# A change to a kernel

A Trainium2 kernel in raw Bass. Each change is traced through the code before it is run; then its result is given, and at the end why.

## The inputs

The reference program's inputs, by name, type and shape:

~~~text
x: float32 [2, 512, 128]
ctx_1024: float32 [2, 77, 128]
g_xattn: float32 [4]
g_ffn: float32 [4]
L0_xattn_Wq: float32 [128, 128]
L0_xattn_Wk: float32 [128, 128]
L0_xattn_Wv: float32 [128, 128]
L0_xattn_Wp: float32 [128, 128]
L0_xattn_focusing_factor: float32 []
L0_ffn_norm_weight: float32 [128]
L0_ffn_router_weight: float32 [16, 128]
L0_ffn_router_bias: float32 [16]
L0_ffn_fc1_weight: float32 [16, 512, 128]
L0_ffn_fc1_bias: float32 [16, 512]
L0_ffn_fc2_weight: float32 [16, 128, 512]
L0_ffn_fc2_bias: float32 [16, 128]
L1_xattn_Wq: float32 [128, 128]
L1_xattn_Wk: float32 [128, 128]
L1_xattn_Wv: float32 [128, 128]
L1_xattn_Wo: float32 [128, 128]
L1_xattn_pre_g: float32 [128]
L1_xattn_pre_b: float32 [128]
L1_xattn_ln_g: float32 [128]
L1_xattn_ln_b: float32 [128]
L1_ffn_Wq: float32 [128, 128]
L1_ffn_bq: float32 [128]
L1_ffn_Wk: float32 [128, 128]
L1_ffn_bk: float32 [128]
L1_ffn_Wv: float32 [128, 128]
L1_ffn_bv: float32 [128]
L1_ffn_Wo: float32 [128, 128]
L1_ffn_bo: float32 [128]
L1_ffn_Wg: float32 [128, 8]
L1_ffn_bg: float32 [8]
L1_ffn_W1: float32 [8, 128, 512]
L1_ffn_b1: float32 [8, 512]
L1_ffn_W2: float32 [8, 512, 128]
L1_ffn_b2: float32 [8, 128]
L1_ffn_g1: float32 [128]
L1_ffn_be1: float32 [128]
L1_ffn_g2: float32 [128]
L1_ffn_be2: float32 [128]
L2_xattn_W_q: float32 [128, 128]
L2_xattn_W_k: float32 [128, 128]
L2_xattn_W_v: float32 [128, 128]
L2_xattn_W_o: float32 [128, 128]
L2_xattn_b_o: float32 [128]
L2_ffn_router_w: float32 [128, 9]
L2_ffn_router_b: float32 [9]
L2_ffn_w1: float32 [8, 128, 512]
L2_ffn_w2: float32 [8, 512, 128]
L3_xattn_ln_gamma: float32 [128]
L3_xattn_ln_beta: float32 [128]
L3_xattn_w_q: float32 [128, 1024]
L3_xattn_w_kv: float32 [128, 2048]
L3_xattn_w_out: float32 [1024, 128]
L3_xattn_b_out: float32 [128]
L3_xattn_gate: float32 [1]
L3_ffn_w_router: float32 [128, 8]
L3_ffn_w1: float32 [8, 128, 512]
L3_ffn_b1: float32 [8, 512]
L3_ffn_w2: float32 [8, 512, 128]
L3_ffn_b2: float32 [8, 128]
~~~

## The kernel

This version passes the check below. Parts that the changes do not touch are left out, as marked.

~~~python
from contextlib import ExitStack
import numpy as np
import concourse.bass as bass
from concourse import mybir
F32 = mybir.dt.float32
BF16 = mybir.dt.bfloat16
ALU = mybir.AluOpType
ACT = mybir.ActivationFunctionType
AX = mybir.AxisListType
P = 128
D = 128
B = 2
N = 512
T = B * N
NT = T // P
HT = NT // B
C = 77
F = 512
FC = F // P
SLOTS = 64
E0 = 16
E = 8
PAIRS = E0 // 2
KEEP = 5
EPS = 1e-5
RING = 6
UB = 5
UW = UB * P
UK = 8 * C
CROSS_KEPT = 12000
NEG = -3.0e38
W_PARTS = [("ctxT", B * C), ("L0_WqT", D), ("L0_WkT", D), ("L0_WvT", D), ("L0_WpT", D), ("L0_routerT", E0),
# ... lines 33 to 39 left out
R_PARTS = [("g_xattn", 4), ("g_ffn", 4), ("gate", 1), ("focus", 1), ("norm_weight", D), ("ln_g", D), ("ln_b", D),
           ("bv", D), ("bo", D), ("g1", D), ("be1", D), ("g2", D), ("be2", D), ("bg", E),
           ("L2_bo", D), ("L2_router_b", E + 1), ("b_out", D)]
C_PARTS = [("ident", P), ("mask16", 16), ("mask8", 8), ("mask2", 2), ("blocks", D), ("order8", 8), ("order9", 9),
           ("cos", N), ("sin", N), ("iota", SLOTS), ("diag", T), ("pairsel", PAIRS * P)]
def columns(parts):
    at, out = 0, {}
    for name, n in parts:
        out[name] = (at, n)
        at += n
    return out, at
W_AT, W_COLS = columns(W_PARTS)
W_FIRST = W_AT["L1x_Wq"][0]
R_AT, R_COLS = columns(R_PARTS)
C_AT, C_COLS = columns(C_PARTS)
C_FIRST = C_AT["cos"][0]
def shape_constants():
    c = np.zeros((P, C_COLS), np.float32)
    def put(name, a):
        at, n = C_AT[name]
        c[0:a.shape[0], at:at + n] = a
# ... lines 61 to 66 left out
    put("order8", np.tile(7 - np.arange(8), (P, 1)))
    put("order9", np.tile(8 - np.arange(9), (P, 1)))
# ... lines 69 to 74 left out
    put("iota", np.tile(1 + np.arange(SLOTS), (P, 1)))
    slot_expert = np.arange(T) // SLOTS
    put("diag", np.tile(np.arange(E0)[:, None] == slot_expert[None], (3, 1)))
# ... lines 78 to 83 left out
def build(nc, wpack, rpack, cpack, ones_in, ctx_rows, x_in, up0, up, b_l0, b2_l1, b2_l3, scratch, out):
    with ExitStack() as ctx:
        def sb(name, shape, dt=F32):
            return ctx.enter_context(nc.sbuf_tensor(name, shape, dt))
        sems = {}
        def sem(name):
            if name not in sems:
                sems[name] = ctx.enter_context(nc.semaphore(name))
            return sems[name]
# ... lines 93 to 95 left out
        CX = sb("CX", [C, B, D])
        B0 = sb("B0", [E0, F + D + 1])
        B2 = sb("B2", [E, 2, D])
        RINGW = sb("RINGW", [P, RING, 2 * F])
        X = sb("X", [P, NT, D])
        XH = sb("XH", [P, NT, D])
        HTR = sb("HTR", [P, T])
        Y = sb("Y", [P, NT, D])
        YT = sb("YT", [P, T])
        ACC = sb("ACC", [P, NT, D])
        TG = sb("TG", [P, 9])
        ST6 = sb("ST6", [P, NT, 6])
        MV = sb("MV", [P, NT, 2])
        RS = sb("RS", [P, NT, 1])
        HALFNEG = sb("HALFNEG", [P, HT])
        REC = sb("REC", [P, 4, 8])
        NTOP = sb("NTOP", [P, 2, 8])
        CTXH = sb("CTXH", [C, B, D])
        CTXN = sb("CTXN", [P, B * C])
        OT = sb("OT", [P, N])
        GL = sb("GL", [P, NT, 16])
        GM = sb("GM", [P, NT, 16])
        GR = sb("GR", [P, NT, 16])
        GC = sb("GC", [P, NT, 16])
        GS = sb("GS", [P, NT, 16])
        G1 = sb("G1", [P, NT])
        G2 = sb("G2", [P, NT])
        COMBT = sb("COMBT", [16, T])
        TMP = sb("TMP", [P, N])
        TMP2 = sb("TMP2", [P, N])
        RK = sb("RK", [P, N])
        RG = sb("RG", [P, N])
        SM = sb("SM", [P, 64])
        BIG = sb("BIG", [P, 22528])
        PS = ctx.enter_context(nc.psum_tensor("PS", [P, 8, 512], F32))
        def w(name, a=0, b=None):
            at, n = W_AT[name]
            return Wt[:, at + a:at + (n if b is None else b)]
        def r(name, rows=P):
            at, n = R_AT[name]
            return Rt[0:rows, at:at + n]
        def c(name, rows=P):
            at, n = C_AT[name]
            return Ct[0:rows, at:at + n]
        ident = c("ident")
        big_at = [0]
        def big(rows, cols, dt=F32):
            n = cols if dt == F32 else (cols + 1) // 2
            a = BIG[0:rows, big_at[0]:big_at[0] + n]
            big_at[0] += n
            assert big_at[0] <= 22528, big_at[0]
            return a if dt == F32 else a.bitcast(dt)
        big_at[0] = 0
        KF = big(C, B * D).rearrange("p (b d) -> p b d", b=B)
        FT = [[big(rows, n) for _ in range(2)] for rows, n in ((C, B * D), (P, N), (P, N))]
        VA = big(C, B * (D + 2)).rearrange("p (b d) -> p b d", b=B)
        KVM = big(P, B * (D + 16)).rearrange("p (b d) -> p b d", b=B)
        QF = big(P, T).rearrange("p (t d) -> p t d", t=NT)
        QT = big(P, T)
        big_at[0] = 0
        LG = big(E0, T)
        LW = big(E0, T)
        CUM = big(E0, T)
        ONESR = big(E0, T)
# ... lines 160 to 162 left out
        XP = big(P, NT * 3 * D, BF16).rearrange("p (t i d) -> p t i d", t=NT, i=3)
        WP = big(P, NT * 48, BF16).rearrange("p (t i e) -> p t i e", t=NT, i=3)
        XET = YT
        GM48 = big(48, T)
        GSL = big(P, PAIRS)
        HS = XH[:, 0:HT, :].rearrange("p t d -> p (t d)")
        HST = XH[:, HT:NT, :].rearrange("p t d -> p (t d)")
        YP = big(P, PAIRS * 3 * D, BF16).rearrange("p (q i d) -> p q i d", q=PAIRS, i=3)
        def cross_buffers(at, tiles_at, k, heads, chunks):
            units = heads // 8
            big_at[0] = at
# ... lines 174 to 189 left out
        CROSS = {1: cross_buffers(16592, 0, 1, 8, 1), 2: cross_buffers(FC * N * 2, 0, 2, 16, 1),
                 3: cross_buffers(FC * N * 2, 0, 3, 16, 8)}
        big_at[0] = 0
        QS = big(75, 16 * T, BF16).rearrange("p (h t) -> p h t", h=16)
        KS = big(75, 16 * T, BF16).rearrange("p (h t) -> p h t", h=16)
        VS = big(P, NT * 16 * 32).rearrange("p (t h d) -> p t h d", t=NT, h=16)
        flat_y = Y[:, :, :].rearrange("p t d -> p (t d)")
        flat_acc = ACC[:, :, :].rearrange("p t d -> p (t d)")
        PIE = [a[:, n * 512:(n + 1) * 512].bitcast(BF16) for a in (flat_y, YT[:, :], flat_acc) for n in (0, 1)]
        PR = [a[:, n * N:(n + 1) * N] for a in (YT[:, :], flat_acc) for n in (0, 1)] + [big(P, N) for _ in range(4)]
        KR = RK[:, :]
        big_at[0] = 0
        HB = [big(P, FC * N).rearrange("p (c n) -> p c n", c=FC) for _ in range(2)]
        IDB = sb("IDB", [P, P], BF16)
        MX = [sb(f"MX{i}", [P, HT, 4]) for i in range(2)]
        MLEFT = sb("MLEFT", [P, HT, 4])
        MTS = sb("MTS", [12, 2, N], BF16)
        MT = [MTS[:, i, :] for i in range(2)]
        FS = sb("FS", [P, 3, 12])
        MPB = sb("MPB", [P, HT, 3, 4], BF16)
        def bc(ap, n, axis):
            a = ap.unsqueeze(axis)
            shape = list(a.shape)
            shape[axis] = n
            return a.to_broadcast(shape)
        def half(b):
            return slice(HT * b, HT * b + HT)
        def cols(b):
            return slice(N * b, N * b + N)
        def tiles(bank):
            return PS[:, bank, :].rearrange("p (t d) -> p t d", t=HT)
        def expert_ready(eng, n):
            eng.wait_ge(sem(f"expert_loaded{n % RING}"), 16 * (n // RING + 1))
        def inputs_ready(eng):
            for name in ("x_loaded", "consts_loaded", "weights_loaded"):
                eng.wait_ge(sem(name), 16)
            eng.wait_ge(sem("rows_loaded"), 16 * 2)
        def rest_ready(eng):
            eng.wait_ge(sem("rest_loaded"), 16 * 5)
        MOE_ORDER = [(e, 0) for e in range(6)] + [(0, 1), (1, 1), (2, 1), (6, 0), (7, 0)] + [(e, 1) for e in range(3, E)]
        BIAS_AT, PREPARE_AT, VW_AT, NEXT_AT = 4, 5, 9, 14
        HALF_DONE = MOE_ORDER.index((E - 1, 0))
        VALUES_AT = 4
        QK_BANKS = ((0, 2), (6, 0))
        def MAX_AHEAD(g, p):
            if g == 0:
                return [(1 + p // 4, (2 * p + n) % 8) for n in range(2)]
            return [(g + 2, p)] if g < 6 else []
        TURN_STEP = {1: 2, 2: 5, 3: 2}
        HALF_STEP = 13
        def second_queries(k, s, chunks):
            n = s - TURN_STEP[k] - 1
            return range(max(2 * n, 0), min(2 * n + 2, chunks)) if n < 3 else range(min(n + 3, chunks), min(n + 4, chunks))
        def query_bank(s, n):
            return 6 + n if s < 5 else 6
        class Steps:
            def __init__(self, eng, s):
                self.eng, self.s, self.n, self.told = eng, s, 0, {}
            def do(self, ins):
                ins.then_inc(self.s, 1)
                self.n += 1
                self.eng.wait_ge(self.s, self.n)
            def settle(self, name):
                self.told[name] = self.told.get(name, 0) + 1
                self.eng.wait_ge(sem(name), self.told[name])
            def mark(self, ins):
                ins.then_inc(self.s, 1)
                self.n += 1
                return self.n
            def until(self, count):
                self.eng.wait_ge(self.s, count)
        block = ctx.enter_context(nc.Block())
        @block.sync
        def _(sp):
            sp.dma_start(X[:, :, :], x_in).then_inc(sem("x_loaded"), 16)
            sp.dma_start(Ct[:, 0:C_FIRST], cpack[:, 0:C_FIRST]).then_inc(sem("consts_loaded"), 16)
            sp.dma_start(Wt[:, 0:W_FIRST], wpack[:, 0:W_FIRST]).then_inc(sem("weights_loaded"), 16)
            sp.dma_start(CX[:, :, :], ctx_rows).then_inc(sem("rows_loaded"), 16)
            sp.dma_start(Rt[:, :], rpack.to_broadcast([P, R_COLS])).then_inc(sem("rows_loaded"), 16)
            sp.dma_start(B0[:, :], b_l0).then_inc(sem("rest_loaded"), 16)
            sp.dma_start(B2[:, 0, :], b2_l1).then_inc(sem("rest_loaded"), 16)
            sp.dma_start(B2[:, 1, :], b2_l3).then_inc(sem("rest_loaded"), 16)
            sp.dma_start(Ct[:, C_FIRST:], cpack[:, C_FIRST:]).then_inc(sem("rest_loaded"), 16)
            sp.dma_start(Wt[:, W_FIRST:], wpack[:, W_FIRST:]).then_inc(sem("rest_loaded"), 16)
            def load_experts(lo, hi):
                for n in range(lo, hi):
                    if n >= RING:
                        sp.wait_ge(sem("expert_used"), n - RING + 1)
                    src = up0[n] if n < E0 else up[n - E0]
                    sp.dma_start(RINGW[:, n % RING, :], src).then_inc(sem(f"expert_loaded{n % RING}"), 16)
            load_experts(0, E0 + RING)
            sp.wait_ge(sem("qk_pieces"), 1)
            sp.dma_start(KS[72:75, :, :].rearrange("p h t -> p (h t)").bitcast(F32), ones_in).then_inc(sem("ones_stacked"), 16)
            for b in range(B):
                for which in range(2):
                    sp.wait_ge(sem("k_pieces" if b and which else "qk_pieces"), 1 if b and which else 2 * b + which + 1)
                    for j in range(3 * which, 3 * which + 3):
                        sp.dma_start(scratch[j, :, cols(b)], PIE[j][:, cols(b)]).then_inc(sem(f"spilled{b}"), 16)
                    sp.wait_ge(sem(f"spilled{b}"), 48 * (which + 1))
                    for i in range(3):
                        if which == 0:
                            src = scratch[0:3, :, cols(b)].rearrange("j (d h) t -> (j d) h t", h=16)
                            sp.dma_start(QS[24 * i:24 * i + 24, :, cols(b)], src).then_inc(sem(f"stacked{b}"), 16)
                        else:
                            src = scratch[3 + i, :, cols(b)].rearrange("(d h) t -> d h t", h=16)
                            sp.dma_start(KS[24 * i:24 * i + 24, :, cols(b)], src.unsqueeze(0).to_broadcast([3, 8, 16, N]))\
                                .then_inc(sem(f"stacked{b}"), 16)
            for g in range(8):
                sp.wait_ge(sem("max_rows"), g + 1)
                b, h0 = g // 4, 4 * (g % 4)
                sp.dma_start(QS[72:75, h0:h0 + 4, cols(b)], MT[g % 2]).then_inc(sem(f"max_stacked{g % 2}"), 16)
            load_experts(E0 + RING, E0 + 3 * E)
            for b in range(B):
                sp.wait_ge(sem("x_final"), b + 1)
                sp.dma_start(out[:, half(b), :], X[:, half(b), :]).then_inc(sem("stored"), 16)
            sp.wait_ge(sem("stored"), 16 * B)
        @block.gpsimd
        def _(pool):
            st = Steps(pool, sem("pool_step"))
            st.do(nc.gpsimd.memset(HALFNEG[:, :], -0.5))
            def inv_root(dst, var, rows=P, n=HT):
                st.do(nc.gpsimd.tensor_scalar(dst, var, EPS, None, ALU.add))
                return nc.gpsimd.tensor_tensor(dst, dst, HALFNEG[0:rows, 0:n], ALU.pow)
            norms = [0]
            def ln(b, double=False):
                norms[0] += 1
                pool.wait_ge(sem("ln_var"), norms[0])
                f, var = RS[:, half(b), 0], MV[:, half(b), 1]
                if double:
                    st.do(nc.gpsimd.tensor_scalar(f, var, 1.0 + EPS, EPS * EPS, ALU.mult, ALU.add))
                    nc.gpsimd.tensor_tensor(f, f, HALFNEG[:, 0:HT], ALU.pow).then_inc(sem("ln_rstd"), 1)
                else:
                    inv_root(f, var).then_inc(sem("ln_rstd"), 1)
            for b in range(B):
                ln(b)
            inputs_ready(pool)
            pool.wait_ge(sem("ctx_var"), 1)
            inv_root(SM[0:C, 40:42], SM[0:C, 32:36].rearrange("p (b v) -> p b v", v=2)[:, :, 1], C, B)\
                .then_inc(sem("ctx_rstd"), 1)
            for b in range(B):
                ln(b, True)
            pool.wait_ge(sem("xn_ready"), 2)
            st.do(nc.gpsimd.tensor_copy(XP[:, :, 0, :], XH[:, :, :]))
            st.do(nc.gpsimd.tensor_tensor(ACC[:, :, :], XH[:, :, :], XP[:, :, 0, :], ALU.subtract))
            st.do(nc.gpsimd.tensor_copy(XP[:, :, 1, :], ACC[:, :, :]))
            st.do(nc.gpsimd.tensor_tensor(ACC[:, :, :], ACC[:, :, :], XP[:, :, 1, :], ALU.subtract))
            nc.gpsimd.tensor_copy(XP[:, :, 2, :], ACC[:, :, :]).then_inc(sem("xp_ready"), 1)
            def cross_setup(k, heads, chunks):
                x = CROSS[k]
                for vt in x["vt"]:
                    st.do(nc.gpsimd.memset(vt, 0.0))
                for ch in range(chunks):
                    hs = slice(2 * ch, 2 * ch + 2) if chunks > 1 else slice(0, heads)
                    n = hs.stop - hs.start
                    mask = c({2: "mask2", 8: "mask8", 16: "mask16"}[n])
                    pool.wait_ge(sem(f"kv{k}_raw"), ch // 3 + 1)
                    for b in range(B):
                        ins = nc.gpsimd.tensor_tensor(x["kt"][:, b, hs, :], bc(x["raw"][0][:, ch, b, :], n, 1), bc(mask, C, 2), ALU.mult)
# ... lines 348 to 354 left out
                ins.then_inc(sem(f"kv{k}_masked"), 1)
            def cross_units(k, heads):
                x = CROSS[k]
                ln(1, k != 2)
                for u in range(NT * heads // 8):
                    pool.wait_ge(sem(f"sum{k}_ready"), u + 1)
                    s = x["sc"][u % 4][:, 0:UK].rearrange("p (h k) -> p h k", h=8)
                    nc.gpsimd.tensor_tensor(s, s, bc(REC[:, u % 4, :], C, 2), ALU.mult).then_inc(sem(f"p{k}_normed"), 1)
                    if k == 2 and u == 1:
                        ln(1)
                    if k > 1 and u == HALF_STEP - 1:
                        ln(0)
            def pads(k):
                for n, s in enumerate(CROSS[k]["sc"]):
                    ins = nc.gpsimd.memset(s[:, UK:UW], 0.0)
                ins.then_inc(sem("pads_ready"), 1)
            cross_setup(1, 8, 1)
            ln(0, True)
            pads(1)
            cross_units(1, 8)
            for n in (3, 4):
                for b in range(B):
                    ln(b)
            pool.wait_ge(sem("k_turned"), 1)
            for i in range(3):
                ins = nc.gpsimd.tensor_copy(PIE[3 + i][:, cols(1)], KR)
                if i < 2:
                    st.do(ins)
                    st.do(nc.gpsimd.tensor_tensor(KR, KR, PIE[3 + i][:, cols(1)], ALU.subtract))
            ins.then_inc(sem("k_pieces"), 1)
            for g in range(8):
                pool.wait_ge(sem("max_done"), 8 * g + 8)
                if g:
                    pool.wait_ge(sem("max_turned"), g)
                m = MX[g % 2]
                st.do(nc.gpsimd.tensor_copy(MPB[:, :, 0, :], m[:, :, :]))
                st.do(nc.gpsimd.tensor_tensor(MLEFT[:, :, :], m[:, :, :], MPB[:, :, 0, :], ALU.subtract))
                st.do(nc.gpsimd.tensor_copy(MPB[:, :, 1, :], MLEFT[:, :, :]))
                st.do(nc.gpsimd.tensor_tensor(MLEFT[:, :, :], MLEFT[:, :, :], MPB[:, :, 1, :], ALU.subtract))
                nc.gpsimd.tensor_copy(MPB[:, :, 2, :], MLEFT[:, :, :]).then_inc(sem("max_pieces"), 1)
            for b in range(B):
                ln(b)
# ... lines 397 to 408 left out
        def _(act):
# ... lines 410 to 415 left out
            def transposed(b, dst, scale=None, bias=None, bank=None):
                turns[0] += 1
                act.wait_ge(sem("tp_done"), turns[0])
                src = PS[:, 6 + b if bank is None else bank, :]
                if scale is None:
                    ins = nc.scalar.activation(dst[:, cols(b)], src, ACT.Copy)
                else:
                    ins = nc.scalar.activation(dst[:, cols(b)], src, ACT.Identity, bias=bias, scale=scale)
                ins.then_inc(sem("tr_ready"), 1)
            def cross_raw(k, r, chunks):
                x = CROSS[k]
                lo, hi = 3 * r, min(3 * r + 3, chunks)
                act.wait_ge(sem(f"kv{k}_done"), r + 1)
                for i in range(2):
                    src = PS[:, 6 + i, 0:(hi - lo) * B * C].rearrange("p (c b k) -> p c b k", c=hi - lo, b=B)
                    ins = nc.scalar.activation(x["raw"][i][:, lo:hi, :, :], src, ACT.Copy)
                ins.then_inc(sem(f"kv{k}_raw"), 1)
            def cross_vw(k, n, units):
                x = CROSS[k]
                b, u = n // units, n % units
                act.wait_ge(sem(f"vw{k}_done"), n + 1)
                nc.scalar.activation(x["vw"][:, b, u, 0:3, :], PS[:, 6, 0:3 * D].rearrange("p (i d) -> p i d", i=3), ACT.Copy)
                nc.scalar.activation(x["vw"][:, b, u, 3:5, :], PS[:, 7, 0:2 * D].rearrange("p (i d) -> p i d", i=2),
                                     ACT.Copy).then_inc(sem(f"vw{k}_ready"), 1)
            def cross_tiles(k, heads, chunks, scale, turn_in):
                x = CROSS[k]
                units = NT * heads // 8
                def q_out(j, bank):
                    act.wait_ge(sem(f"q{k}_done"), j + 1)
                    nc.scalar.activation(x["qc"][:, j // chunks, j % chunks, :], PS[:, bank, :], ACT.Copy, scale=scale)\
                        .then_inc(sem(f"q{k}_ready"), 1)
# ... lines 447 to 449 left out
                for s in range(units + 3):
# ... lines 451 to 474 left out
                    if k > 1 and s == HALF_STEP + 2:
                        transposed(0, HTR)
            def focus_ln(fi, rows, groups):
                t1, t2 = FT[fi]
                act.wait_ge(sem("focus_abs"), fi + 1)
                nc.scalar.activation(t1, t2, ACT.Ln, bias=SM[0:rows, 63:64]).then_inc(sem("focus_ln"), 1)
            def focus_exp(fi, rows, groups):
                t1, t2 = FT[fi]
                act.wait_ge(sem("focus_max"), fi + 1)
                for g in range(groups):
                    ins = nc.scalar.activation(t2[:, g * D:(g + 1) * D], t1[:, g * D:(g + 1) * D], ACT.Exp,
                                               bias=FS[0:rows, fi, 4 + g:5 + g], accum_out=FS[0:rows, fi, 8 + g:9 + g])
                ins.then_inc(sem("focus_exp"), 1)
# ... lines 488 to 503 left out
            def router_exp(k, n):
                act.wait_ge(sem("router_shifted"), k + 1)
                nc.scalar.activation(GM[:, :, 0:n], GL[:, :, 0:n], ACT.Exp).then_inc(sem("router_exp"), 1)
# ... lines 507 to 511 left out
            for n in range(2):
                act.wait_ge(sem("gathered"), n + 1)
                nc.scalar.activation(XET[:, cols(n)], PS[:, 4 + n, :], ACT.Copy).then_inc(sem("gathered_ready"), 1)
            def slots_out(q):
                act.wait_ge(sem("slots_turned"), q + 1)
                nc.scalar.activation(S0T[:, q, :], PS[:, 4 + q % 2, :].bitcast(BF16), ACT.Copy)\
                    .then_inc(sem("slots_turned_ready"), 1)
# ... lines 519 to 554 left out
            for b in range(B):
                transposed(b, YT)
                act.wait_ge(sem("l1_wo"), b + 1)
                nc.scalar.activation(ACC[:, half(b), :], tiles(b), ACT.Gelu).then_inc(sem("l1_wo_gelu"), 1)
            for b in range(B):
                transposed(b, HTR)
            def max_rows(g):
                act.wait_ge(sem("max_turned"), g + 1)
                if g >= 2:
                    act.wait_ge(sem(f"max_stacked{g % 2}"), 16 * (g // 2))
                nc.scalar.activation(MT[g % 2], PS[0:12, 7, 0:256].bitcast(BF16), ACT.Copy).then_inc(sem("max_rows"), 1)
            def heads_copy(g):
                act.wait_ge(sem("pv_done"), 4 * g + 4)
                if g:
                    act.wait_ge(sem("heads_turned"), g)
                nc.scalar.activation(OT[:, :], PS[:, 6, :], ACT.Copy).then_inc(sem("heads_copied"), 1)
# ... lines 571 to 595 left out
        def _(dve):
# ... lines 597 to 601 left out
            def ln_stats(b, src):
                h = range(HT * b, HT * b + HT)
                norms[0] += 1
                for t in h:
                    ins = v.bn_stats(ST6[:, t, :], src[:, t, :])
                st.do(ins)
                for t in h:
                    ins = v.bn_aggr(MV[:, t, :], ST6[:, t, :])
                ins.then_inc(sem("ln_var"), 1)
                st.settle("ln_var")
            def ln_apply(b, src, earlier=0):
                dve.wait_ge(sem("ln_rstd"), norms[0] - earlier)
                for t in range(HT * b, HT * b + HT):
                    ins = v.tensor_scalar(XH[:, t, :], src[:, t, :], MV[:, t, 0:1], RS[:, t, 0:1],
                                          ALU.subtract, ALU.mult)
                return ins
            def ln(b, src):
                ln_stats(b, src)
                return ln_apply(b, src)
            def gain(b, name, name2):
                st.do(v.tensor_tensor(XH[:, half(b), :], XH[:, half(b), :], bc(r(name), HT, 1), ALU.mult))
                return v.tensor_tensor(XH[:, half(b), :], XH[:, half(b), :], bc(r(name2), HT, 1), ALU.add)
            def keep_largest(dst, val, rows, groups, n, order, keep):
# ... lines 625 to 631 left out
                for s in range(1, n + 1):
                    if s < n:
                        G = (even, odd)[s % 2]
# ... lines 635 to 645 left out
                return v.scalar_tensor_tensor(out=dst, in0=R.rearrange("p i g -> p g i"), scalar=keep - 0.5, in1=val,
                                              op0=ALU.is_lt, op1=ALU.mult)
            def split3(dsts, src, left):
                st.do(v.tensor_copy(dsts[0], src))
                st.do(v.tensor_tensor(left, src, dsts[0], ALU.subtract))
                st.do(v.tensor_copy(dsts[1], left))
                st.do(v.tensor_tensor(left, left, dsts[1], ALU.subtract))
                return v.tensor_copy(dsts[2], left)
            def add_to_x(b, src, gate):
                st.do(v.scalar_tensor_tensor(out=X[:, half(b), :], in0=src, scalar=TG[:, gate:gate + 1],
                                             in1=X[:, half(b), :], op0=ALU.mult, op1=ALU.add))
# ... lines 657 to 672 left out
            st.settle("ctx_normed")
            def focus_abs(fi, src, rows, groups):
                t1, t2 = (a.rearrange("p (g d) -> p g d", g=groups) for a in FT[fi])
                st.do(v.tensor_scalar(t1, src, -0.01, None, ALU.mult))
                v.tensor_tensor(t2, src, t1, ALU.max).then_inc(sem("focus_abs"), 1)
                st.settle("focus_abs")
                dve.wait_ge(sem("focus_abs"), fi + 1)
                v.tensor_reduce(FS[0:rows, fi, 0:groups], t2, AX.X, ALU.add).then_inc(sem("focus_sum"), 1)
                st.settle("focus_sum")
            def focus_max(fi, rows, groups):
                t1 = FT[fi][0]
                dve.wait_ge(sem("focus_ln"), fi + 1)
                st.do(v.tensor_scalar(t1, t1, r("focus", rows), None, ALU.mult))
                v.tensor_reduce(FS[0:rows, fi, 4:4 + groups], t1.rearrange("p (g d) -> p g d", g=groups), AX.X, ALU.max,
                                negate=True).then_inc(sem("focus_max"), 1)
                st.settle("focus_max")
            def focus_keep(fi, dst, rows, groups):
                t2 = FT[fi][1].rearrange("p (g d) -> p g d", g=groups)
                fs = FS[0:rows, fi, :]
                dve.wait_ge(sem("focus_exp"), fi + 1)
                st.do(v.reciprocal(fs[:, 8:8 + groups], fs[:, 8:8 + groups]))
                st.do(v.tensor_scalar(fs[:, 0:groups], fs[:, 0:groups], 1.0 / D, 1e-6, ALU.mult, ALU.add))
                st.do(v.tensor_tensor(fs[:, 0:groups], fs[:, 0:groups], fs[:, 8:8 + groups], ALU.mult))
                for g in range(groups):
                    ins = v.tensor_scalar(t2[:, g, :], t2[:, g, :], fs[:, g:g + 1], None, ALU.mult)
                st.do(ins)
                flat = t2.rearrange("p g (h i) -> p (g h) i", i=8)
                return keep_largest(dst, flat, rows, groups * 16, 8, c("order8", rows), KEEP)
# ... lines 701 to 744 left out
            def router(k, n, src, bias):
# ... lines 746 to 750 left out
                st.do(v.tensor_reduce(G1[:, :], gl, AX.X, ALU.max))
                v.tensor_tensor(gl, gl, bc(G1[:, :], n, 2), ALU.subtract).then_inc(sem("router_shifted"), 1)
                st.settle("router_shifted")
                dve.wait_ge(sem("router_exp"), k + 1)
# ... lines 755 to 792 left out
            for q in range(PAIRS):
                dve.wait_ge(sem("expert_used"), 2 * q + 2)
                st.do(v.tensor_scalar(TMP[:, 0:D], PS[:, 3, 0:D], GSL[:, q:q + 1], None, ALU.mult))
                split3([YP[:, q, i, :] for i in range(3)], TMP[:, 0:D], TMP2[:, 0:D]).then_inc(sem("yp_ready"), 1)
                st.settle("yp_ready")
            def next_apply(b):
                ln_apply(b, X).then_inc(sem("xh_ready"), 1)
                st.settle("xh_ready")
            def level0_out(b):
                dve.wait_ge(sem("scattered"), b + 1)
                add_to_x(b, tiles(4 + b), 4)
                ln_stats(b, X)
            level0_out(0)
            next_apply(0)
            def cross_tiles(k, heads, tail, before):
                x = CROSS[k]
                per = heads // 8
# ... lines 810 to 892 left out
            def keep_o(t, o):
                v.tensor_copy(Y[:, t, :], o).then_inc(sem("o_read"), 1)
                st.settle("o_read")
            cross_tiles(1, 8, keep_o, [level0_out, next_apply])
            def level1_residual(b):
                dve.wait_ge(sem("l1_wo_gelu"), b + 1)
                st.do(v.tensor_tensor(Y[:, half(b), :], ACC[:, half(b), :], XH[:, half(b), :], ALU.add))
                add_to_x(b, Y[:, half(b), :], 1)
            ln_stats(1, Y)
            level1_residual(0)
            st.do(ln_apply(1, Y))
            gain(1, "ln_g", "ln_b").then_inc(sem("xh_ready"), 1)
            st.settle("xh_ready")
            ln_stats(0, X)
            st.do(v.memset(VS[:, half(0), :, :], 0.0))
            ln_apply(0, X).then_inc(sem("xh_ready"), 1)
            st.settle("xh_ready")
            dve.wait_ge(sem("xh_ready"), 6)
            level1_residual(1)
            ln_stats(1, X)
            st.do(v.memset(VS[:, half(1), :, :], 0.0))
            ln_apply(1, X).then_inc(sem("xh_ready"), 1)
            st.settle("xh_ready")
            st.do(v.memset(VS[:, :, :, 8:9], 1.0))
            for b in range(B):
                dve.wait_ge(sem("qk_done"), 2 * b + 1)
                for which in range(2):
                    n = QK_BANKS[b][which]
                    names = (("bq", "bqR"), ("bk", "bkR"))[which]
                    dve.wait_ge(sem("qk_done"), 2 * b + which + 1)
                    st.do(v.scalar_tensor_tensor(out=TMP[:, :], in0=PS[:, n, :], scalar=w(names[0]), in1=c("cos"),
                                                 op0=ALU.add, op1=ALU.mult))
                    st.do(v.scalar_tensor_tensor(out=TMP2[:, :], in0=PS[:, n + 1, :], scalar=w(names[1]), in1=c("sin"),
                                                 op0=ALU.add, op1=ALU.mult))
                    if b and which:
                        v.tensor_tensor(KR, TMP[:, :], TMP2[:, :], ALU.add).then_inc(sem("k_turned"), 1)
                        st.settle("k_turned")
                        continue
                    st.do(v.tensor_tensor(TMP[:, :], TMP[:, :], TMP2[:, :], ALU.add))
                    split3([PIE[3 * which + i][:, cols(b)] for i in range(3)], TMP[:, :], TMP2[:, :])\
                        .then_inc(sem("qk_pieces"), 1)
                    st.settle("qk_pieces")
                dve.wait_ge(sem("v_done"), b + 1)
                v.tensor_tensor(VS[:, half(b), :, 0:8], PS[:, 4 + b, :].rearrange("p (t h i) -> p t h i", t=HT, i=8),
                                bc(r("bv"), HT, 1).rearrange("p t (h i) -> p t h i", i=8), ALU.add).then_inc(sem("v_ready"), 1)
                st.settle("v_ready")
            def maximum(g, un):
                i = 8 * g + un
                dve.wait_ge(sem("max_scores"), i + 1)
                if un == 0 and g >= 2:
                    dve.wait_ge(sem("max_pieces"), g - 1)
                v.tensor_reduce(MX[g % 2][:, 2 * (un % 2):2 * (un % 2) + 2, un // 2], PS[:, 2 * (i % 2):2 * (i % 2) + 2, :], AX.X,
                                ALU.max, negate=True).then_inc(sem("max_done"), 1)
                st.settle("max_done")
            def heads_out(g):
                b, g4 = g // 4, g % 4
                dve.wait_ge(sem("heads_turned"), g + 1)
                o = PS[:, 7, :].rearrange("p (t j r) -> p t j r", t=HT, r=32)
                rec = SM[:, 16:32].rearrange("p (t h) -> p t h", t=HT)
                st.do(v.reciprocal(rec, o[:, :, :, 8]))
                v.tensor_tensor(Y[:, half(b), 32 * g4:32 * g4 + 32].rearrange("p t (j i) -> p t j i", i=8),
                                o[:, :, :, 0:8], bc(rec, 8, 3), ALU.mult).then_inc(sem("heads_ready"), 1)
                st.settle("heads_ready")
            def attention_residual(b):
                dve.wait_ge(sem("l1f_o"), b + 1)
                st.do(v.tensor_tensor(TMP[:, :].rearrange("p (t d) -> p t d", t=HT), tiles(5 * b), bc(r("bo"), HT, 1), ALU.add))
                st.do(v.tensor_tensor(Y[:, half(b), :], TMP[:, :].rearrange("p (t d) -> p t d", t=HT), XH[:, half(b), :], ALU.add))
                st.do(ln(b, Y))
                gain(b, "g1", "be1").then_inc(sem("xh_ready"), 1)
                st.settle("xh_ready")
            for un in range(8):
                maximum(0, un)
            for b in range(B):
                dve.wait_ge(sem(f"spilled{b}"), 16 * 6)
            for g in range(8):
                for p in range(8):
                    for g2, un in MAX_AHEAD(g, p):
                        maximum(g2, un)
                    if g and p == 5:
                        heads_out(g - 1)
# ... lines 973 to 976 left out
            def out_stats(b):
                ln_stats(b, ACC)
            def out_norm(b):
                st.do(ln_apply(b, ACC))
                st.do(gain(b, "g2", "be2"))
            def out_add(b):
                add_to_x(b, XH[:, half(b), :], 5)
                ln_stats(b, X)
            moe(1, 0, [out_stats, out_norm, out_add, next_apply])
            def tail2(t, o):
                v.tensor_tensor(TMP[:, 0:D], o, r("L2_bo"), ALU.add).then_inc(sem("o_read"), 1)
                st.settle("o_read")
                st.do(v.scalar_tensor_tensor(out=X[:, t, :], in0=TMP[:, 0:D], scalar=TG[:, 2:3], in1=X[:, t, :],
                                             op0=ALU.mult, op1=ALU.add))
# ... lines 991 to 994 left out
            def level2_out(b):
                add_to_x(b, ACC[:, half(b), :], 6)
                ln_stats(b, X)
            moe(2, None, [level2_out, next_apply])
            def tail3(t, o):
                v.tensor_tensor(TMP[:, 0:D], o, r("b_out"), ALU.add).then_inc(sem("o_read"), 1)
                st.settle("o_read")
                st.do(v.tensor_scalar(TMP[:, 0:D], TMP[:, 0:D], TG[:, 8:9], None, ALU.mult))
                st.do(v.scalar_tensor_tensor(out=X[:, t, :], in0=TMP[:, 0:D], scalar=TG[:, 3:4], in1=X[:, t, :],
                                             op0=ALU.mult, op1=ALU.add))
# ... lines 1005 to 1007 left out
            def finish(b):
                v.scalar_tensor_tensor(out=X[:, half(b), :], in0=ACC[:, half(b), :], scalar=TG[:, 7:8],
                                       in1=X[:, half(b), :], op0=ALU.mult, op1=ALU.add).then_inc(sem("x_final"), 1)
                st.settle("x_final")
            moe(3, 1, [finish])
            finish(1)
        @block.tensor
        def _(pe):
# ... lines 1016 to 1018 left out
            def turn(m, b, src, ready, value, bank=None):
                turns[m, b] = len(turns) + 1
                pe.wait_ge(sem(ready), value)
                for j in range(HT):
                    ins = tp(PS[:, 6 + b if bank is None else bank, j * P:(j + 1) * P], src[:, HT * b + j, :], ident)
                ins.then_inc(sem("tp_done"), 1)
            def turned(m, b):
                pe.wait_ge(sem("tr_ready"), turns[m, b])
            def tile_of(a, b, j):
                return a[:, (HT * b + j) * P:(HT * b + j + 1) * P]
            def cross_kv(k, r, chunks, wk, wv, keys):
                lo, hi = 3 * r, min(3 * r + 3, chunks)
                if r:
                    pe.wait_ge(sem(f"kv{k}_raw"), r)
                for ch in range(lo, hi):
                    at = (ch - lo) * B * C
                    mm(PS[:, 6, at:at + B * C], wk[:, ch * D:(ch + 1) * D], keys, start=True, stop=True)
                    ins = mm(PS[:, 7, at:at + B * C], wv[:, ch * D:(ch + 1) * D], w("ctxT"), start=True, stop=True)
                ins.then_inc(sem(f"kv{k}_done"), 1)
            def cross_vw(k, n, units, wo):
# ... lines 1039 to 1055 left out
                ins.then_inc(sem(f"vw{k}_done"), 1)
            def cross_tiles(k, heads, chunks, wq, tm, norms):
                x = CROSS[k]
                per = heads // 8
                units = NT * per
                def query(j, bank):
                    mm(PS[:, bank, :], wq[:, (j % chunks) * D:(j % chunks + 1) * D], HTR[:, cols(j // chunks)],
                       start=True, stop=True).then_inc(sem(f"q{k}_done"), 1)
# ... lines 1064 to 1160 left out
            for b in range(B):
                turned(3, b)
                mm(PS[0:E0, b, :], w("L0_routerT"), HTR[:, cols(b)], start=True, stop=True).then_inc(sem("l0_logits"), 1)
            pe.wait_ge(sem("l0_logits_ready"), 2)
            for t in range(NT):
# ... lines 1166 to 1195 left out
            def slots_turn(q):
                if q >= 2:
                    pe.wait_ge(sem("slots_turned_ready"), q - 1)
                for t in range(NT):
                    ins = tp(PS[:, 4 + q % 2, :].bitcast(BF16)[:, t * P:(t + 1) * P], S0[:, t, q * P:(q + 1) * P], IDB[:, :])
                ins.then_inc(sem("slots_turned"), 1)
            def hidden0(q):
                sel = c("pairsel", E0)[:, q * P:(q + 1) * P]
                mm(PS[:, q % 2, :], sel, B0[:, 0:F], start=True, stop=False)
                for j in range(2):
                    n = 2 * q + j
                    expert_ready(pe, n)
                    ins = mm(PS[64 * j:64 * j + 64, q % 2, :], XET[:, n * SLOTS:(n + 1) * SLOTS],
                             RINGW[:, n % RING, 0:F], start=False, stop=True)
                ins.then_inc(sem("l0_hidden"), 1)
# ... lines 1211 to 1247 left out
                def logits(b):
                    turned(m, b)
                    for t in range(HT * b, HT * b + HT):
                        ins = mm(PS[:, 6, t * 16:t * 16 + n], HTR[:, t * P:(t + 1) * P], router_w, start=True, stop=True)
                    return ins
                logits(0)
                def hidden(i):
                    e, b = MOE_ORDER[i]
                    g, slot = 16 * (k - 1) + i, (E0 + E * (k - 1) + e) % RING
                    if b == 0:
                        expert_ready(pe, E0 + E * (k - 1) + e)
                    for ch in range(FC):
                        if g >= 1:
                            pe.wait_ge(sem("moe_gelu"), 4 * (g - 1) + ch + 1)
                        mm(PS[:, ch, :], RINGW[:, slot, ch * P:(ch + 1) * P], HTR[:, cols(b)], start=True, stop=True)\
                            .then_inc(sem("moe_hidden"), 1)
# ... lines 1264 to 1315 left out
            for b in range(B):
                turn(6, b, XH, "xh_ready", 6 + b + 1)
                turned(6, b)
                for which, names in enumerate((("L1f_Wq", "L1f_WqR"), ("L1f_Wk", "L1f_WkR"))):
                    if b and which:
                        pe.wait_ge(sem("qk_pieces"), 1)
                    for n, name in enumerate(names):
                        ins = mm(PS[:, QK_BANKS[b][which] + n, :], w(name), HTR[:, cols(b)], start=True, stop=True)
                    ins.then_inc(sem("qk_done"), 1)
                for j in range(HT):
                    ins = mm(PS[:, 4 + b, j * D:(j + 1) * D], tile_of(HTR, b, j), w("L1f_Wv"), start=True, stop=True)
                ins.then_inc(sem("v_done"), 1)
            def max_scores(g, un):
                b = g // 4
                i = 8 * g + un
                h = 4 * (g % 4) + un // 2
                if un == 0 and g % 4 == 0:
                    pe.wait_ge(sem(f"stacked{b}"), 16 * 6)
                    pe.wait_ge(sem("k_turned"), 1)
                if i >= 2:
                    pe.wait_ge(sem("max_done"), i - 1)
                for x in range(2):
                    q0 = N * b + (2 * (un % 2) + x) * P
                    ins = mm(PS[:, 2 * (i % 2) + x, :], QS[0:72, h, q0:q0 + P], KS[0:72, h, cols(b)], start=True, stop=True)
                ins.then_inc(sem("max_scores"), 1)
            def turn_max(g):
                pe.wait_ge(sem("max_pieces"), g + 1)
                if g >= 3:
                    pe.wait_ge(sem("heads_ready"), g - 2)
                elif g:
                    pe.wait_ge(sem("max_rows"), g)
                for t in range(HT):
                    ins = tp(PS[0:12, 7, 0:256].bitcast(BF16)[:, t * P:(t + 1) * P],
                             MPB[:, t, :, :].rearrange("p i h -> p (i h)"), IDB[:, :])
                ins.then_inc(sem("max_turned"), 1)
            def attend(g, p):
                b = g // 4
                if g % 4 == 0 and p == 0:
                    pe.wait_ge(sem("v_ready"), 2)
                    pe.wait_ge(sem("ones_stacked"), 16)
                if p == 0:
                    pe.wait_ge(sem(f"max_stacked{g % 2}"), 16 * (g // 2 + 1))
                for i in (2 * p, 2 * p + 1):
                    idx = 16 * g + i
                    h = 4 * (g % 4) + i % 4
                    if idx >= 2:
# ... lines 1362 to 1365 left out
            def values(g, kt):
                b = g // 4
                pe.wait_ge(sem("probs"), 16 * g + 4 * kt + 4)
                if g and kt == 0:
                    pe.wait_ge(sem("heads_copied"), g)
                for j in range(4):
                    idx = 16 * g + 4 * kt + j
                    ins = mm(PS[32 * j:32 * j + 32, 6, :], VS[:, HT * b + kt, 4 * (g % 4) + j, :], PR[idx % 8],
                             start=(kt == 0), stop=(kt == 3))
                ins.then_inc(sem("pv_done"), 1)
            def turn_heads(g):
                pe.wait_ge(sem("heads_copied"), g + 1)
                pe.wait_ge(sem("max_rows"), min(g + 3, 8))
                if g >= 6:
                    pe.wait_ge(sem("heads_ready"), g)
                for t in range(HT):
                    ins = tp(PS[:, 7, t * P:(t + 1) * P], OT[:, t * P:(t + 1) * P], ident)
                ins.then_inc(sem("heads_turned"), 1)
            def attention_out(b):
                turned(7, b)
                for j in range(HT):
                    ins = mm(PS[:, 5 * b, j * D:(j + 1) * D], tile_of(HTR, b, j), w("L1f_Wo"), start=True, stop=True)
                ins.then_inc(sem("l1f_o"), 1)
# ... lines 1389 to 1420 left out
def kernel(**inputs):
# ... lines 1422 to 1426 left out
    def chunked(m):
        return m.reshape(-1, P, m.shape[1]).transpose(1, 0, 2).reshape(P, -1)
    def col(vec):
        return vec.reshape(-1, 1)
# ... lines 1431 to 1447 left out
    rows = {
        "g_xattn": a["g_xattn"], "g_ffn": a["g_ffn"], "gate": a["L3_xattn_gate"], "focus": a["L0_xattn_focusing_factor"].reshape(1),
        "norm_weight": a["L0_ffn_norm_weight"], "ln_g": a["L1_xattn_ln_g"], "ln_b": a["L1_xattn_ln_b"],
        "bv": a["L1_ffn_bv"], "bo": a["L1_ffn_bo"], "g1": a["L1_ffn_g1"], "be1": a["L1_ffn_be1"],
        "g2": a["L1_ffn_g2"], "be2": a["L1_ffn_be2"], "bg": a["L1_ffn_bg"], "L2_bo": a["L2_xattn_b_o"],
        "L2_router_b": a["L2_ffn_router_b"], "b_out": a["L3_xattn_b_out"],
    }
    def experts(w1, w2):
        n = w1.shape[0]
        second = w2.reshape(n, FC, P, D).transpose(0, 2, 1, 3).reshape(n, P, FC * D)
        return np.concatenate([w1, second], 2)
# ... lines 1459 to 1469 left out
        "b2_l1": a["L1_ffn_b2"], "b2_l3": a["L3_ffn_b2"],
    }
    nc = bacc.Bacc("TRN2", target_bir_lowering=False, num_devices=1)
    arrays = {n: np.ascontiguousarray(x) for n, x in arrays.items()}
    t = {n: nc.dram_tensor(n, x.shape, F32, kind="ExternalInput").ap() for n, x in arrays.items()}
    out = nc.dram_tensor("out", (P, NT, D), F32, kind="ExternalOutput").ap()
    scratch = nc.dram_tensor("scratch", (6, P, T), BF16).ap()
    build(nc, t["wpack"], t["rpack"], t["cpack"], t["ones"], t["ctx_rows"], t["x"], t["up0"], t["up"], t["b_l0"],
          t["b2_l1"], t["b2_l3"], scratch, out)
    r = run(nc, [arrays], core_ids=[0])
    return r.results[0]["out"].transpose(1, 0, 2).reshape(B, N, D)
~~~

## The check

Each version is built for the chip and then run in the instruction-level simulator with its race detector on. The run must end, and the outputs must be finite and agree with the reference within bounds. A version can fail by a data race, a semaphore race, a deadlock, NaN or inf, wrong values, a read of memory that it has not written, or a refusal by the build. The simulator fills memory that was never written with NaN and refuses most reads of bytes that still belong to an earlier tile.

## Change 1, to the kernel above

~~~diff
--- before.py
+++ after.py
@@ -193,11 +193,10 @@
         QS = big(75, 16 * T, BF16).rearrange("p (h t) -> p h t", h=16)
         KS = big(75, 16 * T, BF16).rearrange("p (h t) -> p h t", h=16)
         VS = big(P, NT * 16 * 32).rearrange("p (t h d) -> p t h d", t=NT, h=16)
-        flat_y = Y[:, :, :].rearrange("p t d -> p (t d)")
         flat_acc = ACC[:, :, :].rearrange("p t d -> p (t d)")
-        PIE = [a[:, n * 512:(n + 1) * 512].bitcast(BF16) for a in (flat_y, YT[:, :], flat_acc) for n in (0, 1)]
+        PIE = [RINGW[:, j, 0:512].bitcast(BF16) for j in range(6)]
         PR = [a[:, n * N:(n + 1) * N] for a in (YT[:, :], flat_acc) for n in (0, 1)] + [big(P, N) for _ in range(4)]
-        KR = RK[:, :]
+        TURNED = [RG[:, :], RK[:, :]]
         big_at[0] = 0
         HB = [big(P, FC * N).rearrange("p (c n) -> p c n", c=FC) for _ in range(2)]
         IDB = sb("IDB", [P, P], BF16)
@@ -277,27 +276,37 @@
                         sp.wait_ge(sem("expert_used"), n - RING + 1)
                     src = up0[n] if n < E0 else up[n - E0]
                     sp.dma_start(RINGW[:, n % RING, :], src).then_inc(sem(f"expert_loaded{n % RING}"), 16)
-            load_experts(0, E0 + RING)
-            sp.wait_ge(sem("qk_pieces"), 1)
+            load_experts(0, E0)
+            def spill(b, which, lo, hi):
+                for n in range(lo, hi):
+                    j = n % 3 if which == 0 else 3 + n // 3
+                    sp.dma_start(scratch[which, n * P:(n + 1) * P, cols(b)], PIE[j][:, cols(b)]).then_inc(sem(f"spilled{b}"), 16)
+            def stack(b, which, heads, signal):
+                rows = scratch[which].rearrange("(r h) t -> r h t", h=16)
+                for lo, hi in ((0, 64), (64, 72)):
+                    sp.dma_start((QS, KS)[which][lo:hi, heads, cols(b)], rows[lo:hi, heads, cols(b)]).then_inc(sem(signal), 16)
+            first, rest, every = slice(0, 4), slice(4, 16), slice(0, 16)
+            for which in range(2):
+                sp.wait_ge(sem("qk_pieces"), which + 1)
+                spill(0, which, 0, 9)
+            for which in range(2):
+                sp.wait_ge(sem("spilled0"), 16 * 9 * (which + 1))
+                stack(0, which, first, "stacked_first")
             sp.dma_start(KS[72:75, :, :].rearrange("p h t -> p (h t)").bitcast(F32), ones_in).then_inc(sem("ones_stacked"), 16)
-            for b in range(B):
-                for which in range(2):
-                    sp.wait_ge(sem("k_pieces" if b and which else "qk_pieces"), 1 if b and which else 2 * b + which + 1)
-                    for j in range(3 * which, 3 * which + 3):
-                        sp.dma_start(scratch[j, :, cols(b)], PIE[j][:, cols(b)]).then_inc(sem(f"spilled{b}"), 16)
-                    sp.wait_ge(sem(f"spilled{b}"), 48 * (which + 1))
-                    for i in range(3):
-                        if which == 0:
-                            src = scratch[0:3, :, cols(b)].rearrange("j (d h) t -> (j d) h t", h=16)
-                            sp.dma_start(QS[24 * i:24 * i + 24, :, cols(b)], src).then_inc(sem(f"stacked{b}"), 16)
-                        else:
-                            src = scratch[3 + i, :, cols(b)].rearrange("(d h) t -> d h t", h=16)
-                            sp.dma_start(KS[24 * i:24 * i + 24, :, cols(b)], src.unsqueeze(0).to_broadcast([3, 8, 16, N]))\
-                                .then_inc(sem(f"stacked{b}"), 16)
+            for which in range(2):
+                stack(0, which, rest, "stacked_rest")
             for g in range(8):
                 sp.wait_ge(sem("max_rows"), g + 1)
                 b, h0 = g // 4, 4 * (g % 4)
                 sp.dma_start(QS[72:75, h0:h0 + 4, cols(b)], MT[g % 2]).then_inc(sem(f"max_stacked{g % 2}"), 16)
+                if g in (0, 1):
+                    sp.wait_ge(sem("late_pieces"), g + 1)
+                    spill(1, g, 0, 9)
+                if g in (1, 2):
+                    sp.wait_ge(sem("spilled1"), 16 * 9 * g)
+                    stack(1, g - 1, every, "stacked_second")
+            sp.wait_ge(sem("spilled1"), 16 * 18)
+            load_experts(E0, E0 + RING)
             load_experts(E0 + RING, E0 + 3 * E)
             for b in range(B):
                 sp.wait_ge(sem("x_final"), b + 1)
@@ -375,13 +384,18 @@
             for n in (3, 4):
                 for b in range(B):
                     ln(b)
-            pool.wait_ge(sem("k_turned"), 1)
-            for i in range(3):
-                ins = nc.gpsimd.tensor_copy(PIE[3 + i][:, cols(1)], KR)
-                if i < 2:
-                    st.do(ins)
-                    st.do(nc.gpsimd.tensor_tensor(KR, KR, PIE[3 + i][:, cols(1)], ALU.subtract))
-            ins.then_inc(sem("k_pieces"), 1)
+            nc.gpsimd.memset(VS[:, :, :, 9:32], 0.0)
+            nc.gpsimd.memset(VS[:, :, :, 8:9], 1.0).then_inc(sem("v_padded"), 1)
+            for which in range(2):
+                left = TURNED[which]
+                pool.wait_ge(sem("late_turned"), which + 1)
+                for i in range(3):
+                    piece = PIE[3 * which + i][:, cols(1)]
+                    ins = nc.gpsimd.tensor_copy(piece, left)
+                    if i < 2:
+                        st.do(ins)
+                        st.do(nc.gpsimd.tensor_tensor(left, left, piece, ALU.subtract))
+                ins.then_inc(sem("late_pieces"), 1)
             for g in range(8):
                 pool.wait_ge(sem("max_done"), 8 * g + 8)
                 if g:
@@ -904,16 +918,13 @@
             gain(1, "ln_g", "ln_b").then_inc(sem("xh_ready"), 1)
             st.settle("xh_ready")
             ln_stats(0, X)
-            st.do(v.memset(VS[:, half(0), :, :], 0.0))
             ln_apply(0, X).then_inc(sem("xh_ready"), 1)
             st.settle("xh_ready")
             dve.wait_ge(sem("xh_ready"), 6)
             level1_residual(1)
             ln_stats(1, X)
-            st.do(v.memset(VS[:, half(1), :, :], 0.0))
             ln_apply(1, X).then_inc(sem("xh_ready"), 1)
             st.settle("xh_ready")
-            st.do(v.memset(VS[:, :, :, 8:9], 1.0))
             for b in range(B):
                 dve.wait_ge(sem("qk_done"), 2 * b + 1)
                 for which in range(2):
@@ -924,9 +935,9 @@
                                                  op0=ALU.add, op1=ALU.mult))
                     st.do(v.scalar_tensor_tensor(out=TMP2[:, :], in0=PS[:, n + 1, :], scalar=w(names[1]), in1=c("sin"),
                                                  op0=ALU.add, op1=ALU.mult))
-                    if b and which:
-                        v.tensor_tensor(KR, TMP[:, :], TMP2[:, :], ALU.add).then_inc(sem("k_turned"), 1)
-                        st.settle("k_turned")
+                    if b:
+                        v.tensor_tensor(TURNED[which], TMP[:, :], TMP2[:, :], ALU.add).then_inc(sem("late_turned"), 1)
+                        st.settle("late_turned")
                         continue
                     st.do(v.tensor_tensor(TMP[:, :], TMP[:, :], TMP2[:, :], ALU.add))
                     split3([PIE[3 * which + i][:, cols(b)] for i in range(3)], TMP[:, :], TMP2[:, :])\
@@ -962,8 +973,6 @@
                 st.settle("xh_ready")
             for un in range(8):
                 maximum(0, un)
-            for b in range(B):
-                dve.wait_ge(sem(f"spilled{b}"), 16 * 6)
             for g in range(8):
                 for p in range(8):
                     for g2, un in MAX_AHEAD(g, p):
@@ -1329,9 +1338,13 @@
                 b = g // 4
                 i = 8 * g + un
                 h = 4 * (g % 4) + un // 2
-                if un == 0 and g % 4 == 0:
-                    pe.wait_ge(sem(f"stacked{b}"), 16 * 6)
-                    pe.wait_ge(sem("k_turned"), 1)
+                if un == 0 and g == 0:
+                    pe.wait_ge(sem("stacked_first"), 16 * 4)
+                    pe.wait_ge(sem("late_turned"), 2)
+                if un == 0 and g == 1:
+                    pe.wait_ge(sem("stacked_rest"), 16 * 4)
+                if un == 0 and g == 4:
+                    pe.wait_ge(sem("stacked_second"), 16 * 4)
                 if i >= 2:
                     pe.wait_ge(sem("max_done"), i - 1)
                 for x in range(2):
@@ -1352,6 +1365,7 @@
                 b = g // 4
                 if g % 4 == 0 and p == 0:
                     pe.wait_ge(sem("v_ready"), 2)
+                    pe.wait_ge(sem("v_padded"), 1)
                     pe.wait_ge(sem("ones_stacked"), 16)
                 if p == 0:
                     pe.wait_ge(sem(f"max_stacked{g % 2}"), 16 * (g // 2 + 1))
@@ -1473,7 +1487,7 @@
     arrays = {n: np.ascontiguousarray(x) for n, x in arrays.items()}
     t = {n: nc.dram_tensor(n, x.shape, F32, kind="ExternalInput").ap() for n, x in arrays.items()}
     out = nc.dram_tensor("out", (P, NT, D), F32, kind="ExternalOutput").ap()
-    scratch = nc.dram_tensor("scratch", (6, P, T), BF16).ap()
+    scratch = nc.dram_tensor("scratch", (2, 72 * 16, T), BF16).ap()
     build(nc, t["wpack"], t["rpack"], t["cpack"], t["ones"], t["ctx_rows"], t["x"], t["up0"], t["up"], t["b_l0"],
           t["b2_l1"], t["b2_l3"], scratch, out)
     r = run(nc, [arrays], core_ids=[0])
~~~

### Trace

1. The diff, in order.
- `PIE` moves from `flat_y`, `YT` and `flat_acc` to `RINGW[:, j, 0:512]`. `KR` becomes `TURNED = [RG, RK]`.
- Sync queue: loads stop at `E0`. `spill` sends nine blocks per operand, `stack` reads them back, and the semaphores are `spilled0/1`, `stacked_first`, `stacked_rest`, `stacked_second`. Second-half spills sit inside the `max_rows` loop, and experts 16..21 load after it.
- Gpsimd: two `VS` memsets with `v_padded`, then splits of both late operands with `late_turned` and `late_pieces`.
- Vector: `VS` memsets removed, both b=1 results go to `TURNED`, and the `spilled{b}` waits are removed.
- Tensor: `max_scores` gets new waits, and `attend` waits on `v_padded`.
- `scratch` becomes (2, 1152, 1024) BF16.

2. Shapes. 512 fp32 columns bitcast to BF16 give 1024 = T, so `PIE[j][:, cols(1)]` is columns 512..1023, inside slot j. In `spill`, n runs 0..8 and the rows n*128..n*128+127 end at 1152. In `(r h)` with h=16, r runs 0..71, so block n becomes rows 8n..8n+7, with d = 0..7. Q takes piece n%3 and K takes piece n//3, so the nine (q, k) pairs each appear once. The old stacking had row 24i+8j+d hold q piece j and k piece i, the same layout. Destinations 0:64 and 64:72 fit 75 partitions. The layout is right.

3. Do the pieces overwrite live expert weights? With only experts 0..15 loaded, slots 0..5 hold experts 12, 13, 14, 15, 10, 11. The vector engine writes `PIE[0]` after `qk_done` reaches 1. That increment sits on a matmul behind every level-0 expert matmul, and the Trainium skill (TensorE) states that matmuls complete in program order. The PE had passed `expert_ready` for these slots, so the loads had landed. This closes.

4. Could experts 16..21 overwrite pieces? They are issued after `spilled1` reaches 16*18 = 288, the total of both b=1 groups, so every b=1 source read is finished. The b=0 groups total 288 as well, and the second pass of the `spilled0` loop waits for 288. Gpsimd's last piece write precedes `late_pieces` 2. The loads are ordered behind all readers.

5. Could the queue order deadlock? At g=0 the queue waits `max_rows` 1. That needs `max_pieces` 1, which Gpsimd produces only after both late splits, and those need `late_turned` 1 and 2. The vector engine supplies them from `qk_done` 3 and 4, before any `maximum`. The group-0 scores need `stacked_first` 64 (two operands times two DMAs), issued before the loop. `stacked_rest` is also issued before it. For g=4, `stacked_second` 64 comes from g=1 and g=2, whose own `max_rows` waits are for 2 and 3 only. No cycle appears in the printed lines. `moe` is partly left out, so its expert waits are not judged beyond the load order.

6. `VS`. It starts at fp32 column 8192+8192 = 16384 of `BIG` and spans 4096 columns, overlapping the level-1 cross area that begins at 16592. Gpsimd clears it after the four `ln` calls of `for n in (3, 4)`. The last one needs `ln_stats(1, X)`, which follows `level1_residual(1)` and its `l1_wo_gelu` 2, past the cross reads. The bias add writes columns 0:8; the memsets write 9:32 and 8:9. Both are needed by `values`, and `attend` waits `v_padded`. The two memsets touch disjoint columns on the same partitions, so each Q7 core clears its own share in order. No gap was found here.

7. `TURNED`. `RG` and `RK` are written by the vector engine, each with an increment of `late_turned`; Gpsimd waits 1 then 2. Each in-place subtraction is followed by a `st.do` wait. Later vector use of these buffers follows `max_pieces` waits, which stand behind the splits. The removed `spilled{b}` waits were for the DMAs that read the pieces in `Y`, `YT` and `ACC`, which no longer hold pieces. The removed `k_turned` wait is replaced by `late_turned` 2 before PSUM banks are reused.

8. Spill counts for b=0. The first loop is:
`sp.wait_ge(sem("qk_pieces"), which + 1)` then `spill(0, which, 0, 9)`.
Trip which=0 issues nine DMAs on `spilled0`, worth 144. Trip which=1 waits only for `qk_pieces` 2, then issues nine more on the same semaphore. Only afterwards comes `sp.wait_ge(sem("spilled0"), 16 * 9 * (which + 1))`, first with value 144. Can increments other than those of the first nine meet that wait? Eighteen transfers worth 288 may be in flight. The `qk_pieces` wait concerns the vector engine's split and says nothing of DMA completion.

9. Does the shared issuing queue order them? The Trainium skill (DMA: Bandwidth & Descriptors) says that completion is not FIFO per issuing engine, and that two in-flight DMAs sharing a semaphore can pass an intermediate threshold before the earlier one has fully landed. For example, eight whole transfers of the Q group plus some engine increments of the last Q block and some of K blocks add up to 144. `stack(0, 0, first, ...)` then reads `scratch[0]` rows whose block is not yet written. The wait at 144 does not identify the Q group.

10. Comparison with the old lines: three DMAs, then a wait for 48, and only then three more up to 96. Each threshold there equals everything issued so far. The new interleaving removes that property, so the old code does not excuse the new wait.

11. The same shape for b=1. At g=0 nine DMAs go out; at g=1 `spill(1, 1, 0, 9)` is issued, and then `sp.wait_ge(sem("spilled1"), 16 * 9 * g)` waits for 144 with possibly eighteen in flight. At g=2 the value is 288, the full total, and is sound. So one ambiguous wait exists per half.

12. Other new counts: `stacked_first`, `stacked_rest` and `stacked_second` are each waited at 64, their full totals. `ones_stacked` has one DMA. `late_pieces` comes from one ordered engine. All sound.

13. Weighing. Layout, ring reuse, `VS` and queue order hold. The first fault is the wait for `spilled0` at 144, which increments of either spill group can meet. Its consequence is a DRAM read racing a write, but the ambiguous wait is met first. The forecast is a semaphore race at that wait, with a data race on `scratch` as the alternative label.

Verdict before the run: it fails with a semaphore race (chance of passing: 9 in 100).

### Result

The version failed with a semaphore race.

~~~text
SemaphoreRace: SP (I-109) waits for semaphore $113 spilled0 >= 144, which can be met by SP (I-89) (incremented it to 16), SP (I-90) (incremented it to 32), SP (I-91) (incremented it to 48), SP (I-92) (incremented it to 64), SP (I-93) (incremented it to 80), SP (I-94) (incremented it to 96), SP (I-95) (incremented it to 112), SP (I-96) (incremented it to 128), SP (I-97) (incremented it to 144) and also by SP (I-99) (incremented it to 160), SP (I-100) (incremented it to 176), SP (I-101) (incremented it to 192), SP (I-102) (incremented it to 208), SP (I-103) (incremented it to 224), SP (I-104) (incremented it to 240), SP (I-105) (incremented it to 256), SP (I-106) (incremented it to 272), SP (I-107) (incremented it to 288): on hardware the wait may pass after either.
~~~

## Trying a fix

Steps 8, 9 and 11 found this. The message's I-89 to I-97 are the nine Q spills and I-99 to I-107 the nine K spills, all on `spilled0`, so 144 names neither group. `spilled1` has the same slip. Each operand and half needs its own count.

~~~diff
--- before.py
+++ after.py
@@ -281,5 +281,6 @@
                 for n in range(lo, hi):
                     j = n % 3 if which == 0 else 3 + n // 3
-                    sp.dma_start(scratch[which, n * P:(n + 1) * P, cols(b)], PIE[j][:, cols(b)]).then_inc(sem(f"spilled{b}"), 16)
+                    sp.dma_start(scratch[which, n * P:(n + 1) * P, cols(b)], PIE[j][:, cols(b)])\
+                        .then_inc(sem(f"spilled{b}_{which}"), 16)
             def stack(b, which, heads, signal):
                 rows = scratch[which].rearrange("(r h) t -> r h t", h=16)
@@ -291,5 +292,5 @@
                 spill(0, which, 0, 9)
             for which in range(2):
-                sp.wait_ge(sem("spilled0"), 16 * 9 * (which + 1))
+                sp.wait_ge(sem(f"spilled0_{which}"), 16 * 9)
                 stack(0, which, first, "stacked_first")
             sp.dma_start(KS[72:75, :, :].rearrange("p h t -> p (h t)").bitcast(F32), ones_in).then_inc(sem("ones_stacked"), 16)
@@ -304,7 +305,8 @@
                     spill(1, g, 0, 9)
                 if g in (1, 2):
-                    sp.wait_ge(sem("spilled1"), 16 * 9 * g)
+                    sp.wait_ge(sem(f"spilled1_{g - 1}"), 16 * 9)
                     stack(1, g - 1, every, "stacked_second")
-            sp.wait_ge(sem("spilled1"), 16 * 18)
+            for which in range(2):
+                sp.wait_ge(sem(f"spilled1_{which}"), 16 * 9)
             load_experts(E0, E0 + RING)
             load_experts(E0 + RING, E0 + 3 * E)
~~~

Each wait for 144 is now the full total of its own semaphore, so only the nine spills of one operand and half can meet it, and both operands may still be in flight together. The patch uses two more semaphores than before, and the last load still follows all b=1 spills. The remaining risk is a second fault hidden behind this one, in the moved `VS` memsets, the reuse of `RINGW`, or a left-out line. Chance of passing: 83 in 100.

The patched version passed the check.

The patch cures the fault: all four semaphores are waited for at their full total. The sentence before the run that each operand and half needs its own count is too strict: with the shared `spilled0`, a wait for 288 before the first `stack` would also name everything issued, as would a wait for 144 before the K spills are issued. It was not run on a chip. The overlap of both operands' spills is kept. The closing loop over `spilled1_0` and `spilled1_1` repeats waits already made at g=1 and g=2, so it adds no order. No run tested the b=1 hunks alone.

## Why change 1 failed

The deciding rule comes from the Trainium skill's DMA page: completion is not FIFO per issuing engine, and in-flight DMAs that share a semaphore can satisfy an intermediate threshold early. Before the change, each spill threshold equalled everything issued so far on its semaphore.

A chip could be harmed too, though this was not run there: `stack(0, 0, first, "stacked_first")` could read `scratch[0]` rows not yet written.

The trace in hindsight. Steps 8 and 9 decided it and hold. Step 10 correctly names what protected the old kernel. Step 11's second ambiguous wait is sound reasoning that no run tested by itself, since the run stopped at the first and the patch mended both. The patched version keeps the ring placement, stacking layout, queue order and `VS` padding, so its pass settles those doubts for the check only. Step 7's claim about later vector use of `RG` and `RK`, step 3's claim about all level-0 expert matmuls and step 6's about the cross reads lean partly on left-out lines.

To carry over. When DMA groups are reordered so that a second group is issued before the first is waited for, check each wait on a shared semaphore for increments that it does not count. Such an increment is safe when it is ordered after the wait, or after the increments that the wait counts. If it is ordered after neither, the threshold does not identify the first group, and the wait must cover both groups or the groups need separate semaphores.
